# A change to a kernel

A Trainium2 kernel in raw Bass. Each change is traced through the code before it is run; then its result is given, and at the end why.

## The inputs

From the reference program:

~~~python
kernel_name = 'mk_audio_tower_d2_tok_audfeat256_r4_16f496'
~~~

The reference program's inputs, by name, type and shape:

~~~text
x: float32 [64, 375, 16]
L0_tok_W: float32 [64, 256]
L0_tok_b: float32 [64]
L0_tok_gamma: float32 [64]
L0_tok_beta: float32 [64]
L0_attn_Wq: float32 [64, 64]
L0_attn_bq: float32 [64]
L0_attn_Wk: float32 [64, 64]
L0_attn_bk: float32 [64]
L0_attn_Wv: float32 [64, 64]
L0_attn_bv: float32 [64]
L0_attn_Wl: float32 [64, 64]
L0_attn_bl: float32 [64]
L0_attn_gamma: float32 [64]
L0_attn_beta: float32 [64]
L0_ffn_router_w: float32 [32, 64]
L0_ffn_router_b: float32 [32]
L0_ffn_W1: float32 [32, 64, 16]
L0_ffn_b1: float32 [32, 16]
L0_ffn_W2: float32 [32, 16, 64]
L0_ffn_b2: float32 [32, 64]
L1_attn_kw1: float32 [64, 64]
L1_attn_kb1: float32 [64]
L1_attn_kw2: float32 [32, 64]
L1_attn_kb2: float32 [32]
L1_attn_qw1: float32 [64, 64]
L1_attn_qb1: float32 [64]
L1_attn_qw2: float32 [32, 64]
L1_attn_qb2: float32 [32]
L1_attn_vw: float32 [64, 64]
L1_attn_vb: float32 [64]
L1_ffn_sW1: float32 [64, 64]
L1_ffn_sb1: float32 [64]
L1_ffn_sW2: float32 [64, 128]
L1_ffn_sb2: float32 [128]
L1_ffn_sW3: float32 [128, 64]
L1_ffn_sb3: float32 [64]
L1_ffn_eW1: float32 [4, 64, 128]
L1_ffn_eb1: float32 [4, 128]
L1_ffn_eW2: float32 [4, 128, 64]
L1_ffn_eb2: float32 [4, 64]
L1_ffn_eW3: float32 [4, 64, 64]
L1_ffn_eb3: float32 [4, 64]
L1_ffn_gW: float32 [64, 4]
L1_ffn_gb: float32 [4]
~~~

## The kernel

This version passes the check below. Parts that the changes do not touch are left out, as marked.

~~~python
from contextlib import ExitStack
import numpy as np
import concourse.bass as bass
from concourse import mybir
B, SEQ, FEAT = 64, 375, 16
PATCH, STRIDE, D = 16, 8, 64
TOK = (SEQ - PATCH) // STRIDE + 1
BLOCKS = TOK + PATCH // STRIDE - 1
P = 128
HALVES = P // D
HB = B // HALVES
CHUNKS = 4
CB = HB // CHUNKS
CW = CB * TOK
PADW = CW + D - TOK
CJ = CB // 2
TT = 60
NT = CW // (2 * TT)
NE, NH = 32, 16
MT = NE * NH // P
KP = 32
SH1, SH2, EH1, EH2, EX = 64, 128, 128, 64, 4
BANKS = 8
BIG = 2.0 ** 100
EPS = 1e-5
PI = float(np.float32(np.pi))
# ... lines 27 to 29 left out
ALU = mybir.AluOpType
ACT = mybir.ActivationFunctionType
LN_EXP = "natural_log_exp_and_others"
AX = mybir.AxisListType
PACK = [
# ... lines 35 to 46 left out
COL, WIDTH = {}, dict(PACK)
# ... lines 48 to 51 left out
PACKW = _at
CUT1 = COL["mean"]
CUT2 = COL["router"]
HID_ACT, HID_DVE = (0, 1, 3, 5, 6), (2, 4, 7)
GT_AT, GATES_IN = 3, ((), (0, 1), (2,), (3,))
E1_ACT = ((0, 1, 3, 4, 5, 7), (0, 2, 4, 6), (0, 2, 4, 6), (0, 2, 4, 6))
RELU_ACT = 2
BN_AFTER = 1
OH_AT = 4
AHEAD = 2
def live(c):
    return 0 <= c < CHUNKS
def psum_plan():
    plan, uses, drains, release, count = {}, [0] * BANKS, [0] * BANKS, [0] * BANKS, 0
    readers = {"k": 2}
    def fill(tile, hold=8):
        nonlocal count
        b = release.index(min(release))
        after = drains[b] + readers.get(tile[0], 1)
        plan[tile] = (b, uses[b], drains[b], after)
        uses[b] += 1
        drains[b] = after
        release[b] = count + hold
        count += 1
# ... lines 76 to 90 left out
    for c in range(CHUNKS + 6):
# ... lines 92 to 98 left out
        if live(c - 1):
            fill(("moe", c - 1), 6)
        if live(c - 2):
            fill(("cen3", c - 2), 16)
# ... lines 103 to 134 left out
def audio_tower_kernel(nc, xblk, wpack, out):
    plan = psum_plan()
    each = range(CHUNKS)
    with ExitStack() as ctx:
        def sb(name, *free, dt=F32):
            return ctx.enter_context(nc.sbuf_tensor(name, [P, *free], dt))
        def sem(name):
            return ctx.enter_context(nc.semaphore(name))
        bank = [ctx.enter_context(nc.psum_tensor(f"bank{i}", [P, 512], F32)) for i in range(BANKS)]
        filled = [sem(f"filled{i}") for i in range(BANKS)]
        drained = [sem(f"drained{i}") for i in range(BANKS)]
        GT = CHUNKS * NT * HALVES
        W = sb("W", PACKW)
        X = sb("X", CHUNKS, HALVES, CB, BLOCKS)
# ... lines 149 to 190 left out
        xh, xl = (t[:, :, 0:CW].bitcast(F32R) for t in (e, q))
        lg = z[:, :, :].rearrange("p c n -> p (c n)")[:, 0:CHUNKS * NT * HALVES * NE].rearrange(
            "p (c g e) -> p c g e", c=CHUNKS, e=NE)
        hh, hlo = xs[:, 0, 0], xs[:, 0, 1]
        twice = hid[:, :, :, :].rearrange("p u i n -> p (u i n)")[:, 0:CHUNKS * CB * 2 * D].rearrange(
            "p (c g i m) -> p c g i m", c=CHUNKS, g=CB, i=2)
        k1, kf, q1, qf = x1, x1, e, e
        spent = X[:, :, :, :, :].rearrange("p c h b t -> p (c h b t)")[:, 0:2 * CHUNKS * CW]
        h1, h2 = (spent[:, i * CHUNKS * CW:(i + 1) * CHUNKS * CW].rearrange("p (c n) -> p c n", n=CW) for i in range(2))
        h3, x4, s1, s2, gT, res = h1, x1, z, (h0, h01), xs[:, 1, 0], h2
        ge = pT[:, :, :, :, :].rearrange("p c b h t -> p (c b h t)").rearrange("p (u i n) -> p u i n", u=2, i=4)
        e2 = diag[:, :, :, :, :].rearrange("p c b h t -> p (c b h t)").rearrange("p (u i n) -> p u i n", u=2, i=4)
        def w(name, lo=0, n=None, rows=slice(0, P)):
            n = WIDTH[name] if n is None else n
            return W[rows, COL[name] + lo:COL[name] + lo + n]
        x_loaded = [sem(f"x_loaded{c}") for c in each]
        w_loaded = [sem(f"w_loaded{i}") for i in range(3)]
        out_stored = sem("out_stored")
        CONSTANTS = 9
        constants = sem("constants")
        sq_ready = [sem(f"sq_ready{i}") for i in range(5)]
        ln_ready = [sem(f"ln_ready{i}") for i in range(5)]
        rstd_ready = [sem(f"rstd_ready{i}") for i in range(5)]
        y_step, y2_ready, h0_ready, h01_ready, h1_ready = (sem(n) for n in ("y_step", "y2_ready", "h0_ready", "h01_ready", "h1_ready"))
        max_ready, e_ready, sum_ready = sem("max_ready"), sem("e_ready"), sem("sum_ready")
        inv_ready = sem("inv_ready")
        p_ready = [sem(f"p{i}_ready") for i in range(2)]
        stats_ready, bn_step, bn_rstd, y_ready = (sem(n) for n in ("stats_ready", "bn_step", "bn_rstd", "y_ready"))
        route_step, oh_ready = [sem(f"route_step{c}") for c in each], sem("oh_ready")
        k_folded, q_folded, kf_ready, qf_ready = (sem(n) for n in ("k_folded", "q_folded", "kf_ready", "qf_ready"))
        weights_split, SPLITS1, SPLITS = sem("weights_split"), 7, 14
        xh_ready = sem("xh_ready")
        xl_ready = [sem(f"xl_ready{c}") for c in each]
        split_moved = [sem(f"split_moved{c}") for c in each]
        part_ready = sem("part_ready")
        gate_step, gate_exp, gp_ready = sem("gate_step"), sem("gate_exp"), sem("gp_ready")
        def ps(tile, rows=slice(0, P), n=CW):
            return bank[plan[tile][0]][rows, 0:n]
        def claim(pe, tile):
            b, use, before, _ = plan[tile]
            if use:
                pe.wait_ge(drained[b], before)
        def full(tile):
            return filled[plan[tile][0]]
        def arrived(eng, tile):
            b, use, _, _ = plan[tile]
            eng.wait_ge(filled[b], use + 1)
        def free(tile):
            return drained[plan[tile][0]]
        def evacuated(eng, tile):
            b, _, _, after = plan[tile]
            eng.wait_ge(drained[b], after)
        def y_wait(eng, c):
            eng.wait_ge(*((y_ready, c + 1) if c < RELU_ACT else (y2_ready, c - RELU_ACT + 1)))
        half = [slice(D * h, D * h + D) for h in range(HALVES)]
        block = ctx.enter_context(nc.Block())
        @block.sync
        def _(sp):
            sp.dma_start(W[:, 0:CUT1], wpack[:, 0:CUT1]).then_inc(w_loaded[0], 16)
            sp.dma_start(W[:, CUT1:CUT2], wpack[:, CUT1:CUT2]).then_inc(w_loaded[1], 16)
            for c in range(1, CHUNKS):
                sp.dma_start(X[:, c], xblk[:, c]).then_inc(x_loaded[c], 16)
            sp.dma_start(W[:, CUT2:PACKW], wpack[:, CUT2:PACKW]).then_inc(w_loaded[2], 16)
            for r in range(2):
                for c in each:
                    n = CHUNKS * r + c
                    if r:
                        arrived(sp, ("hid", c, HALVES * MT - 1))
                    for part, src, ready, count in ((0, xh, xh_ready, n + 1), (1, xl, xl_ready[c], r + 1)):
                        sp.wait_ge(ready, count)
                        for h in range(HALVES):
                            copies = 2 if r == 0 and part == 0 else 1
                            sp.dma_start(xs[half[part], 0:copies, h, c, :].bitcast(F32),
                                         src[half[h], c, :].bitcast(F32).rearrange("p (i n) -> p i n", i=1)
                                         .broadcast_to([D, copies, CW])).then_inc(split_moved[c], 16)
            for c in each:
                evacuated(sp, ("fin", c))
                sp.dma_start(out[:, c], res[:, c, :]).then_inc(out_stored, 16)
            sp.wait_ge(out_stored, 16 * CHUNKS)
        @block.tensor
        def _(pe):
            mm = nc.tensor.matmul
            def centre(i, src, c):
                t = (f"cen{i}", c)
                claim(pe, t)
                mm(ps(t), w("center"), src[:, c, 0:CW], start=True, stop=True).then_inc(full(t), 1)
            def centre_parts(i, c):
                t = (f"cen{i}", c)
                pe.wait_ge(weights_split, SPLITS)
                pe.wait_ge(part_ready, 2 * c + 2)
                claim(pe, t)
                mm(ps(t), center_r[:, :], hh[:, c, :], start=True, stop=False)
                mm(ps(t), center_r[:, :], hlo[:, c, :], start=False, stop=True).then_inc(full(t), 1)
            def variance(i, c):
                pe.wait_ge(sq_ready[i], c + 1)
                t = (f"var{i}", c)
                claim(pe, t)
                mm(ps(t), w("mean"), sq[:, c, :], start=True, stop=True).then_inc(full(t), 1)
            def values(t, x, weight):
                claim(pe, t)
                c = t[1]
                for b in range(CB):
                    j, s = b // 2, b % 2
                    last = mm(bank[plan[t][0]][half[s], j * P:j * P + P], x[:, c, b * TOK:b * TOK + D],
                              w(weight), start=True, stop=True)
                last.then_inc(full(t), 1)
            def products(t, stationary, diagonal):
                claim(pe, t)
                c = t[1]
                for b in range(CB):
                    j, s = b // 2, b % 2
                    last = mm(bank[plan[t][0]][half[s], 2 * j * TOK:2 * (j + 1) * TOK],
                              stationary[:, c, b * TOK:b * TOK + D], diagonal[:, c, b, :, :], start=True, stop=True)
                last.then_inc(full(t), 1)
            def weighted_values(t, pairs):
                claim(pe, t)
                c = t[1]
                for j in range(CJ):
                    for h in range(HALVES):
                        last = mm(bank[plan[t][0]][half[h], 2 * j * TOK:2 * (j + 1) * TOK],
                                  v[:, c, j, h, :], pairs[:, c, HALVES * j + h, :, :], start=True, stop=True)
                last.then_inc(full(t), 1)
            pe.wait_ge(w_loaded[0], 16)
            mm(bank[0][:, 0:2 * D], w("tokW"), w("center"), start=True, stop=True)
            mm(bank[0][:, 2 * D:2 * D + 1], w("center"), w("tokb"), start=True, stop=True).then_inc(full("setup"), 1)
            evacuated(pe, "setup")
            for s in range(CHUNKS + 9):
# ... lines 318 to 347 left out
                if live(s - 7):
                    c = s - 7
                    for i in range(2):
                        pe.wait_ge(p_ready[i], c + 1)
                    for j, n in enumerate(("pta", "ptb")):
                        claim(pe, (n, c))
                        for i in range(4):
# ... lines 355 to 392 left out
            def one_hot_rows(c):
                pe.wait_ge(oh_ready, c + 1)
                for h in range(HALVES):
                    t = ("oh", c, h)
                    claim(pe, t)
                    for u in range(NT):
                        last = mm(bank[plan[t][0]][half[1], 2 * u * TT:2 * (u + 1) * TT],
                                  onehot[:, c % 2, u, h].rearrange("p i e -> p (i e)"),
                                  ident_b[:, :].rearrange("p (s t) -> p s t", s=2)[:, :, 0:TT], start=True, stop=True)
                    last.then_inc(full(t), 1)
            def hidden(c, i):
                t = ("hid", c, i)
                claim(pe, t)
                mm(ps(t), w1s[:, 0, i % MT, :], xs[:, 0, i // MT, c, :], start=True, stop=False)
            def hidden_own(c, i):
                t = ("hid", c, i)
                mm(ps(t), w1s[:, 1, i % MT, :], xs[:, 1, i // MT, c, :], start=False, stop=True).then_inc(full(t), 1)
            for c in range(CHUNKS + 6):
# ... lines 411 to 425 left out
                if live(c - 1):
                    t = ("moe", c - 1)
                    claim(pe, t)
                    for h in range(HALVES):
# ... lines 430 to 434 left out
                               start=False, stop=(m == MT - 1))
                    last.then_inc(full(t), 1)
                if live(c - 2):
                    if c - 2 < CHUNKS - 1:
                        centre_parts(3, c - 2)
                    else:
                        evacuated(pe, ("moe", c - 2))
                        centre(3, h2, c - 2)
                if live(c - 3):
                    variance(3, c - 3)
                for n, behind in (("q1", 6), ("k1", 5)):
                    if live(c - behind):
                        t = (n, c - behind)
                        evacuated(pe, ("cen3", c - behind))
                        claim(pe, t)
                        mm(ps(t), w(n[0] + "w1"), x3[:, c - behind, 0:CW], start=True, stop=True).then_inc(full(t), 1)
                if c == 7:
                    values(("v3", 0), x3, "vw")
            for c in each:
                for n, first_layer, src in (("k2", "k1", k1), ("q2", "q1", q1)):
                    evacuated(pe, (first_layer, c))
                    claim(pe, (n, c))
                    mm(ps((n, c)), w(n[0] + "w2"), src[:, c, 0:CW], start=True, stop=True).then_inc(full((n, c)), 1)
            for c in range(1, CHUNKS):
                values(("v3", c), x3, "vw")
            for s in range(CHUNKS + 4):
                if live(s):
                    pe.wait_ge(kf_ready, s + 1)
                    pe.wait_ge(qf_ready, s + 1)
                    products(("st", s), kf, diag)
                if live(s - 1):
                    evacuated(pe, ("v3", s - 1))
                    evacuated(pe, ("st", s - 1))
                    weighted_values(("ret", s - 1), pT)
                if live(s - 2):
                    evacuated(pe, ("ret", s - 2))
                    centre(4, h3, s - 2)
                if live(s - 3):
                    variance(4, s - 3)
                if live(s - 4):
                    c = s - 4
                    evacuated(pe, ("cen4", c))
                    if c == 0:
                        claim(pe, "gate")
                    for i in range(2 * NT):
                        u, r = i // 2, i % 2
                        at0 = (c * NT + u) * HALVES * EX
                        last = mm(bank[plan["gate"][0]][half[r], at0:at0 + HALVES * EX], x4[:, c, i * TT:i * TT + D],
                                  w("gW"), start=True, stop=True)
                    if c == CHUNKS - 1:
                        last.then_inc(full("gate"), 1)
                    claim(pe, ("s1", c))
                    mm(ps(("s1", c)), w("sW1"), x4[:, c, 0:CW], start=True, stop=True).then_inc(full(("s1", c)), 1)
            for c in each:
                evacuated(pe, ("s1", c))
                for h, n in enumerate(("s2a", "s2b")):
                    claim(pe, (n, c))
                    mm(ps((n, c)), w("sW2", h * P, P), s1[:, c, :], start=True, stop=True).then_inc(full((n, c)), 1)
            for c in range(CHUNKS + 1):
                if c < CHUNKS:
                    pe.wait_ge(weights_split, SPLITS)
                    pe.wait_ge(split_moved[c], 128)
                    for i in range(HALVES * EX):
                        h, x = i // EX, i % EX
                        t = ("e1", c, i)
                        claim(pe, t)
                        mm(ps(t), e1s[:, 0, x, :], xs[:, 0, h, c, :], start=True, stop=False)
                        mm(ps(t), e1s[:, 1, x, :], xs[:, 0, h, c, :], start=False, stop=True).then_inc(full(t), 1)
                        if i == GT_AT:
# ... lines 504 to 512 left out
                if c:
# ... lines 514 to 525 left out
                        for pair in range(2):
                            i = 2 * h + pair
                            t = ("g", c - 1, i)
                            claim(pe, t)
                            mm(ps(t), gsel[:, i, :], gT[:, c - 1, :], start=True, stop=True).then_inc(full(t), 1)
                    t = ("fin", c - 1)
                    claim(pe, t)
                    mm(ps(t), b3s[:, :], gT[:, c - 1, :], start=True, stop=False)
                    for h, n in enumerate(("s2a", "s2b")):
                        evacuated(pe, (n, c - 1))
                        mm(ps(t, half[h]), w("sW3"), s2[h][:, c - 1, :], start=False, stop=False)
                    for pair in range(2):
                        for h in range(HALVES):
                            evacuated(pe, ("g", c - 1, 2 * h + pair))
                            last = mm(ps(t, half[h]), w("eW3", pair * D, D), ge[:, (c - 1) % 2, 2 * h + pair, :],
                                      start=False, stop=(pair == 1))
                    last.then_inc(full(t), 1)
        @block.scalar
        def _(act):
            f = nc.scalar.activation
            def square(i, tile, c, bias=0.0):
                arrived(act, (tile, c))
                f(sq[:, c, :], ps((tile, c)), ACT.Square, bias=bias).then_inc(sq_ready[i], 1)
            def log_variance(i, c):
                t = (f"var{i}", c)
                arrived(act, t)
                f(lnv[:, c, :], ps(t), ACT.Ln, bias=eps[:, 0:1]).then_inc(free(t), 1)
            def deviation(i, c):
                evacuated(act, (f"var{i}", c))
                f(rstd[:, c, :], lnv[:, c, :], ACT.Exp, scale=-0.5).then_inc(rstd_ready[i], 1)
            def split_hi(x, tile, c):
                evacuated(act, (tile, c))
                f(xh[:, c, :], x[:, c, 0:CW], ACT.Copy).then_inc(xh_ready, 1)
            act.dma_start(X[:, 0], xblk[:, 0]).then_inc(x_loaded[0], 16)
            def residual_hi(i, tile, h, c):
                evacuated(act, (tile, c))
                f(hh[:, c, :], h[:, c, :], ACT.Copy).then_inc(part_ready, 1)
            act.preload_act_table_set(LN_EXP)
            act.wait_ge(constants, 1)
            evacuated(act, "setup")
            for s in range(CHUNKS + 9):
                if live(s):
                    square(0, "tok", s, tokW[:, 2 * D:2 * D + 1])
                if live(s - 1):
                    log_variance(0, s - 1)
                if live(s - 1):
                    deviation(0, s - 1)
                if live(s - 2):
                    square(1, "cen1", s - 2)
                if live(s - 3):
                    log_variance(1, s - 3)
                if live(s - 3):
                    deviation(1, s - 3)
                if live(s - 4):
                    c = s - 4
                    act.wait_ge(w_loaded[1], 16)
                    arrived(act, ("q", c))
                    f(q[:, c, 0:CW], ps(("q", c)), ACT.Identity, bias=w("bq")).then_inc(free(("q", c)), 1)
                    act.wait_ge(constants, CONSTANTS)
                    arrived(act, ("k", c))
                    f(diag[half[1], c, :, 1, :], ps(("k", c), half[1]).rearrange("p (b t) -> p b t", t=TOK),
                      ACT.Identity, bias=w("bk", rows=half[1])).then_inc(free(("k", c)), 1)
                if live(s - 5):
                    c = s - 5
                    evacuated(act, ("s", c))
                    f(e[:, c, 0:CW], e[:, c, 0:CW], ACT.Exp, scale=1.0 / D).then_inc(e_ready, 1)
                    arrived(act, ("v", c))
                    f(v[:, c].rearrange("p j h d -> p (j h d)"), ps(("v", c), n=CB * D), ACT.Copy)\
                        .then_inc(free(("v", c)), 1)
                if live(s - 7):
                    c = s - 7
                    arrived(act, ("pta", c))
                    for r in range(2):
                        rows = slice(D * r, D * r + TOK)
                        last = f(pT[rows, c, 0:4, r, :],
                                 bank[plan[("pta", c)][0]][rows, :].rearrange("p (g s n) -> p g s n", s=2, n=D)[:, :, r, 0:TOK],
                                 ACT.Copy)
                    last.then_inc(free(("pta", c)), 1)
                if live(s - 9):
                    c = s - 9
                    act.wait_ge(stats_ready, c + 1)
                    f(hl[:, c, 0:CW], ps(("wl", c)), ACT.Identity, bias=w("bl")).then_inc(free(("wl", c)), 1)
            act.wait_ge(bn_step, 4)
            f(bn[:, 5:6], bank[plan["bn1"][0]][:, 1:2], ACT.Ln, bias=bn[:, 4:5]).then_inc(free("bn1"), 1)
            evacuated(act, "bn1")
            f(bn[:, 6:7], bn[:, 5:6], ACT.Exp, scale=-0.5).then_inc(bn_rstd, 1)
            act.wait_ge(bn_step, 6)
            for c in range(RELU_ACT):
                f(hl[:, c, 0:CW], hl[:, c, 0:CW], ACT.Relu, bias=bn[:, 8:9], scale=bn[:, 7:8]).then_inc(y_ready, 1)
            for s in range(CHUNKS + 4):
                if live(s):
                    square(2, "cen2", s)
                if live(s - 1):
                    log_variance(2, s - 1)
                    deviation(2, s - 1)
                if live(s - 2):
                    split_hi(x2, "cen2", s - 2)
            def route_rows(c):
                for h in range(HALVES):
                    t = ("oh", c, h)
                    arrived(act, t)
                    f(xs[half[1], 1, h, c, :], ps(t, half[1]), ACT.Copy).then_inc(free(t), 1)
            route_rows(0)
            for c in range(CHUNKS + 4):
                if 0 <= c - 2 < CHUNKS - 1:
                    residual_hi(3, "moe", h2, c - 2)
                if live(c):
                    if c >= 2:
                        arrived(act, ("moe", c - 2))
                    for i in HID_ACT:
                        t = ("hid", c, i)
                        arrived(act, t)
                        f(hid[:, c % 2, i, :], ps(t), ACT.Relu).then_inc(free(t), 1)
                        if i == OH_AT - 1 and live(c + 1):
                            route_rows(c + 1)
                if live(c - 2):
                    square(3, "cen3", c - 2)
                if live(c - 3):
                    log_variance(3, c - 3)
                    deviation(3, c - 3)
            act.preload_act_table(ACT.Tanh)
            for c in each:
                for n, dst in (("k1", k1), ("q1", q1)):
                    arrived(act, (n, c))
                    f(dst[:, c, 0:CW], ps((n, c)), ACT.Tanh, bias=w(n[0] + "b1")).then_inc(free((n, c)), 1)
            for c in each:
                for n, dst in (("k2", kf), ("q2", qf)):
                    arrived(act, (n, c))
                    f(dst[:, c, 0:CW], ps((n, c)), ACT.Tanh, bias=w(n[0] + "b2")).then_inc(free((n, c)), 1)
            act.preload_act_table(ACT.Sin)
            for c in each:
                act.wait_ge(k_folded, c + 1)
                f(kf[:, c, 0:CW], kf[:, c, 0:CW], ACT.Sin, bias=w("sbias"), scale=PI).then_inc(kf_ready, 1)
                act.wait_ge(q_folded, c + 1)
                for h in range(HALVES):
                    last = f(diag[half[h], c, :, h, :], qf[half[h], c, 0:CW].rearrange("p (b t) -> p b t", t=TOK),
                             ACT.Sin, bias=w("sbias", rows=half[h]), scale=PI)
                last.then_inc(qf_ready, 1)
            act.preload_act_table_set(LN_EXP)
            for s in range(2, CHUNKS + 4):
# ... lines 666 to 677 left out
            for c in each:
                for h, n in enumerate(("s2a", "s2b")):
                    arrived(act, (n, c))
                    f(s2[h][:, c, :], ps((n, c)), ACT.Relu, bias=w("sb2")).then_inc(free((n, c)), 1)
            act.wait_ge(gate_step, 17)
            f(gs[:, 5, :], gs[:, 4, :], ACT.Exp).then_inc(gate_exp, 1)
            for c in range(CHUNKS + 1):
                if c < CHUNKS:
                    if c >= 2:
                        arrived(act, ("e2", c - 2, 3))
                    for i in E1_ACT[c]:
# ... lines 689 to 691 left out
                        if i == 4 and c == 1:
                            t = ("gt", 0)
                            arrived(act, t)
                            f(gT[:, 0, :], ps(t), ACT.Copy).then_inc(free(t), 1)
                if c:
                    for i in range(4):
# ... lines 698 to 703 left out
        def _(pool):
            pool.memset(eps[:, :], EPS).then_inc(constants, 1)
            for t in (x1, q, e, x2):
                pool.memset(t[:, :, CW:PADW], 0.0).then_inc(constants, 1)
            pool.memset(twice[:, :, :, :, TOK:D].rearrange("p c g i m -> p (c g i) m"), 0.0).then_inc(constants, 1)
            for t in (diag, pT):
                pool.memset(t[:, :, :, :, :], 0.0).then_inc(constants, 1)
            pool.memset(gp[:, :, :, :].bitcast(F32), 0.0).then_inc(constants, 1)
            for c in each:
                pool.wait_ge(h0_ready, c + 1)
                evacuated(pool, ("cen1", c))
                pool.tensor_tensor(h01[:, c, :], h0[:, c, :], x1[:, c, 0:CW], ALU.add).then_inc(h01_ready, 1)
            for c in each:
                pool.wait_ge(inv_ready, c + 1)
                pool.tensor_tensor(twice[:, c, :, 1, 0:TOK], e[:, c, 0:CW].rearrange("p (g m) -> p g m", m=TOK),
                                   rinv[:, c, :].rearrange("p (g o) -> p g o", o=1).broadcast_to([P, CB, TOK]),
                                   ALU.mult).then_inc(p_ready[1], 1)
            pool.wait_ge(w_loaded[1], 16)
            pool.tensor_copy(ident_b[:, :], w("ident")).then_inc(weights_split, 1)
            pool.wait_ge(w_loaded[2], 16)
            n = 1
            def split_lo(x, c, count):
                pool.wait_ge(xh_ready, count)
                pool.tensor_tensor(xl[:, c, :], x[:, c, 0:CW], xh[:, c, :], ALU.subtract).then_inc(xl_ready[c], 1)
            for name, dst in (("W1", w1s[:, 0].rearrange("p m k -> p (m k)")),
                              ("M1", w1s[:, 1].rearrange("p m k -> p (m k)")),
                              ("B2", b2s[:, :, :].rearrange("p h m -> p (h m)")),
                              ("ident", ident_r), ("center", center_r), ("gsel", gsel), ("eW1", e1s), ("eB3", b3s[:, :])):
                if name == "ident":
                    assert n == SPLITS1
                    for c in each:
                        split_lo(x2, c, c + 1)
                src = w(name)
                if name in ("ident", "center", "gsel"):
                    flat = dst[:, :] if name != "gsel" else dst[:, :, :].rearrange("p i m -> p (i m)")
                    pool.tensor_copy(flat, src).then_inc(weights_split, 1)
                    n += 1
                elif name in ("W1", "M1", "B2", "eB3"):
                    pool.tensor_copy(dst, src).then_inc(weights_split, 1)
                    n += 1
                    for rows in {"W1": (), "M1": (half[0], slice(D + NE, P)), "B2": (slice(D + NE, P),), "eB3": (half[1],)}[name]:
                        pool.wait_ge(weights_split, n)
                        pool.tensor_tensor(dst[rows], w(name, rows=rows), dst[rows], ALU.subtract)\
                            .then_inc(weights_split, 1)
                        n += 1
                else:
                    hi, lo = (dst[:, i].rearrange("p x m -> p (x m)") for i in range(2))
                    pool.tensor_copy(hi, src).then_inc(weights_split, 1)
                    n += 1
                    pool.wait_ge(weights_split, n)
                    pool.tensor_tensor(lo, src, hi, ALU.subtract).then_inc(weights_split, 1)
                    n += 1
                pool.wait_ge(weights_split, n)
            assert n == SPLITS
            for c in range(CHUNKS - 1):
                pool.wait_ge(part_ready, 2 * c + 1)
                pool.tensor_tensor(hlo[:, c, :], h2[:, c, :], hh[:, c, :], ALU.subtract).then_inc(part_ready, 1)
            for c in each:
                split_lo(x4, c, CHUNKS + c + 1)
        @block.vector
        def _(dve):
            tt, ts, stt = nc.vector.tensor_tensor, nc.vector.tensor_scalar, nc.vector.scalar_tensor_tensor
            def across(column, n):
                return column.rearrange("p (g o) -> p g o", o=1).broadcast_to([column.shape[0], column.shape[1], n])
            def normalise(i, dst, c):
                dve.wait_ge(rstd_ready[i], c + 1)
                t = (f"cen{i}", c)
                tt(dst[:, c, 0:CW], ps(t), rstd[:, c, :], ALU.mult).then_inc(free(t), 1)
            arrived(dve, "setup")
            nc.vector.tensor_copy(tokW[:, :], bank[0][:, 0:2 * D + 1]).then_inc(free("setup"), 1)
            evacuated(dve, "setup")
            for s in range(CHUNKS + 10):
                if live(s - 1):
                    c = s - 1
                    dve.wait_ge(rstd_ready[0], c + 1)
                    t = ("tok", c)
                    stt(out=z[:, c, :], in0=ps(t), scalar=tokW[:, 2 * D:2 * D + 1], in1=rstd[:, c, :],
                        op0=ALU.add, op1=ALU.mult).then_inc(free(t), 1)
                    evacuated(dve, t)
                    ts(h0[:, c, :], z[:, c, :], w("tokg"), w("tokbeta"), ALU.mult, ALU.add).then_inc(h0_ready, 1)
                if live(s - 3):
                    normalise(1, x1, s - 3)
                if live(s - 4):
                    c = s - 4
                    dve.wait_ge(w_loaded[1], 16)
                    dve.wait_ge(constants, CONSTANTS)
                    arrived(dve, ("k", c))
                    ts(diag[half[0], c, :, 0, :], ps(("k", c), half[0]).rearrange("p (b t) -> p b t", t=TOK),
                       w("bk", rows=half[0]), None, ALU.add).then_inc(free(("k", c)), 1)
                if live(s - 5):
                    c = s - 5
                    arrived(dve, ("s", c))
                    scores = ps(("s", c)).rearrange("p (b m) -> p b m", b=CB)
                    nc.vector.reduce_max(mx[:, c, :], scores, AX.X).then_inc(max_ready, 1)
                    dve.wait_ge(max_ready, c + 1)
                    tt(e[:, c, 0:CW].rearrange("p (b m) -> p b m", b=CB), scores, across(mx[:, c, :], TOK),
                       ALU.subtract).then_inc(free(("s", c)), 1)
                if live(s - 6):
                    c = s - 6
                    ec = e[:, c, 0:CW].rearrange("p (b m) -> p b m", b=CB)
                    dve.wait_ge(e_ready, c + 1)
                    nc.vector.reduce_sum(rsum[:, c, :], ec, AX.X).then_inc(sum_ready, 1)
                    dve.wait_ge(sum_ready, c + 1)
                    nc.vector.reciprocal(rinv[:, c, :], rsum[:, c, :]).then_inc(inv_ready, 1)
                    dve.wait_ge(inv_ready, c + 1)
                    tt(twice[:, c, :, 0, 0:TOK], ec, across(rinv[:, c, :], TOK), ALU.mult).then_inc(p_ready[0], 1)
                if live(s - 7):
                    c = s - 7
                    arrived(dve, ("ptb", c))
                    for r in range(2):
                        rows = slice(D * r, D * r + TOK)
                        last = nc.vector.tensor_copy(
                            pT[rows, c, 4:8, r, :],
                            bank[plan[("ptb", c)][0]][rows, :].rearrange("p (g s n) -> p g s n", s=2, n=D)[:, :, r, 0:TOK])
# ... lines 818 to 822 left out
                if live(s - 9):
                    c = s - 9
                    arrived(dve, ("wl", c))
                    nc.vector.bn_stats(stats[:, c, :], ps(("wl", c))).then_inc(stats_ready, 1)
            dve.wait_ge(stats_ready, CHUNKS)
            nc.vector.bn_aggr(bn[:, 0:2], stats[:, :, :]).then_inc(bn_step, 1)
            arrived(dve, "bn1")
            mean = bank[plan["bn1"][0]][:, 0:1]
            tt(bn[:, 3:4], bn[:, 0:1], mean, ALU.subtract).then_inc(bn_step, 1)
            stt(out=bn[:, 2:3], in0=mean, scalar=-1.0, in1=w("bl"), op0=ALU.mult, op1=ALU.subtract).then_inc(bn_step, 1)
            dve.wait_ge(bn_step, 2)
            stt(out=bn[:, 4:5], in0=bn[:, 3:4], scalar=bn[:, 3:4], in1=eps[:, 0:1], op0=ALU.mult, op1=ALU.add)\
# ... lines 835 to 851 left out
            def logits(c):
                t = ("lg", c)
                arrived(dve, t)
                tt(lg[:, c].rearrange("p (u h) e -> p u (h e)", u=NT),
                   ps(t, n=NT * HALVES * NE).rearrange("p (u g) -> p u g", u=NT),
                   w("routerb").rearrange("p (o g) -> p o g", o=1).broadcast_to([P, NT, HALVES * NE]),
                   ALU.add).then_inc(free(t), 1)
            def largest(c):
                evacuated(dve, ("lg", c))
                nc.vector.reduce_max(lmx[:, c, :], lg[:, c], AX.X).then_inc(route_step[c], 1)
            def mark(c):
                dve.wait_ge(route_step[c], 1)
                tt(first[:, c], lg[:, c], across(lmx[:, c, :], NE), ALU.is_equal).then_inc(route_step[c], 1)
            def rank_marks(c):
                dve.wait_ge(route_step[c], 2)
                by_tile = first[:, c].rearrange("p (u h) e -> p u (h e)", u=NT)
                tt(by_tile, by_tile, w("rank").rearrange("p (o g) -> p o g", o=1).broadcast_to([P, NT, HALVES * NE]),
                   ALU.mult).then_inc(route_step[c], 1)
            def first_rank(c):
                dve.wait_ge(route_step[c], 3)
                nc.vector.reduce_max(lmx[:, c, :], first[:, c], AX.X).then_inc(route_step[c], 1)
            def one_hot(c):
                dve.wait_ge(route_step[c], 4)
                if c >= 2:
                    arrived(dve, ("oh", c - 2, 1))
                groups = NT * HALVES
                tt(onehot[:, c % 2].rearrange("p u h i e -> p (u h) i e"),
                   first[:, c].rearrange("p g (i e) -> p g i e", i=1).broadcast_to([P, groups, 2, NE]),
                   lmx[:, c, :].rearrange("p (g i e) -> p g i e", i=1, e=1).broadcast_to([P, groups, 2, NE]),
                   ALU.is_equal).then_inc(oh_ready, 1)
# ... lines 882 to 908 left out
            for c in range(CHUNKS + 4):
                if live(c):
                    if c >= 2:
                        arrived(dve, ("moe", c - 2))
                    for i in HID_DVE:
                        t = ("hid", c, i)
# ... lines 915 to 917 left out
                        one_hot(3)
                if live(c - 1):
                    t = ("moe", c - 1)
                    arrived(dve, t)
                    stt(out=h2[:, c - 1, :], in0=ps(t), scalar=0.0, in1=h1[:, c - 1, :],
                        op0=ALU.max, op1=ALU.add).then_inc(free(t), 1)
                if live(c - 3):
                    normalise(3, x3, c - 3)
            def layer1_values(c):
                t = ("v3", c)
                arrived(dve, t)
                tt(v[:, c].rearrange("p j h d -> p (j h d)"), ps(t, n=CB * D), w("vb"), ALU.add).then_inc(free(t), 1)
            layer1_values(0)
            for c in each:
                for n, folded, dst in (("k2", k_folded, kf), ("q2", q_folded, qf)):
                    evacuated(dve, (n, c))
                    stt(out=dst[:, c, 0:CW], in0=dst[:, c, 0:CW], scalar=w("fold"), in1=dst[:, c, 0:CW],
                        op0=ALU.mult, op1=ALU.min).then_inc(folded, 1)
            for c in range(1, CHUNKS):
                layer1_values(c)
            for s in range(CHUNKS + 4):
                if live(s):
                    t = ("st", s)
                    arrived(dve, t)
                    for r in range(2):
                        rows = slice(D * r, D * r + TOK)
                        last = tt(pT[rows, s, :, r, :], ps(t, rows).rearrange("p (g n) -> p g n", n=TOK),
                                  w("causal", rows=rows).rearrange("p (o n) -> p o n", o=1).broadcast_to([TOK, CB, TOK]),
                                  ALU.mult)
                    last.then_inc(free(t), 1)
                if live(s - 1):
                    t = ("ret", s - 1)
                    arrived(dve, t)
                    tt(h3[:, s - 1, :], ps(t), h2[:, s - 1, :], ALU.add).then_inc(free(t), 1)
                if live(s - 3):
                    normalise(4, x4, s - 3)
            arrived(dve, "gate")
            G = slice(0, P)
            tt(gl[G].rearrange("p (t h) e -> p t (h e)", h=HALVES),
               ps("gate", G, GT * EX).rearrange("p (t g) -> p t g", g=HALVES * EX),
               w("gb", rows=G).rearrange("p (o g) -> p o g", o=1).broadcast_to([P, GT // HALVES, HALVES * EX]),
               ALU.add).then_inc(free("gate"), 1)
            evacuated(dve, "gate")
            rank = w("grank", 0, EX, G).rearrange("p (o e) -> p o e", o=1).broadcast_to([P, GT, EX])
            nc.vector.reduce_max(gs[G, 0, :], gl[G], AX.X).then_inc(gate_step, 1)
            dve.wait_ge(gate_step, 1)
            tt(gl[G], gl[G], across(gs[G, 0, :], EX), ALU.subtract).then_inc(gate_step, 1)
            dve.wait_ge(gate_exp, 1)
            nc.vector.reduce_sum(gs[G, 1, :], ga[G], AX.X).then_inc(gate_step, 1)
            dve.wait_ge(gate_step, 3)
            nc.vector.reciprocal(gs[G, 2, :], gs[G, 1, :]).then_inc(gate_step, 1)
            dve.wait_ge(gate_step, 4)
            tt(ga[G], ga[G], across(gs[G, 2, :], EX), ALU.mult).then_inc(gate_step, 1)
            dve.wait_ge(gate_step, 5)
            nc.vector.reduce_max(gs[G, 0, :], ga[G], AX.X).then_inc(gate_step, 1)
            dve.wait_ge(gate_step, 6)
            tt(gc[G], ga[G], across(gs[G, 0, :], EX), ALU.is_equal).then_inc(gate_step, 1)
            dve.wait_ge(gate_step, 7)
            tt(gc[G], gc[G], rank, ALU.mult).then_inc(gate_step, 1)
            dve.wait_ge(gate_step, 8)
            nc.vector.reduce_max(gs[G, 3, :], gc[G], AX.X).then_inc(gate_step, 1)
            dve.wait_ge(gate_step, 9)
            tt(gm1[G], gc[G], across(gs[G, 3, :], EX), ALU.is_equal).then_inc(gate_step, 1)
            dve.wait_ge(gate_step, 10)
            stt(out=gl[G], in0=gm1[G], scalar=-2.0, in1=ga[G], op0=ALU.mult, op1=ALU.add).then_inc(gate_step, 1)
            dve.wait_ge(gate_step, 11)
            nc.vector.reduce_max(gs[G, 1, :], gl[G], AX.X).then_inc(gate_step, 1)
            dve.wait_ge(gate_step, 12)
            tt(gc[G], gl[G], across(gs[G, 1, :], EX), ALU.is_equal).then_inc(gate_step, 1)
            dve.wait_ge(gate_step, 13)
            tt(gc[G], gc[G], rank, ALU.mult).then_inc(gate_step, 1)
            dve.wait_ge(gate_step, 14)
            nc.vector.reduce_max(gs[G, 3, :], gc[G], AX.X).then_inc(gate_step, 1)
            dve.wait_ge(gate_step, 15)
            tt(gm2[G], gc[G], across(gs[G, 3, :], EX), ALU.is_equal).then_inc(gate_step, 1)
            tt(gs[G, 4, :], gs[G, 1, :], gs[G, 0, :], ALU.subtract).then_inc(gate_step, 1)
            dve.wait_ge(gate_exp, 2)
            ts(gs[G, 6, :], gs[G, 5, :], 1.0, None, ALU.add).then_inc(gate_step, 1)
            dve.wait_ge(gate_step, 18)
            nc.vector.reciprocal(gs[G, 2, :], gs[G, 6, :]).then_inc(gate_step, 1)
            dve.wait_ge(gate_step, 19)
            tt(gs[G, 7, :], gs[G, 5, :], gs[G, 2, :], ALU.mult).then_inc(gate_step, 1)
# ... lines 1000 to 1008 left out
            gates = gates.rearrange("p t (r g) -> p t r g", r=1).broadcast_to([P, CHUNKS * NT, 2, HALVES * EX])
            nc.vector.tensor_copy(hi, gates).then_inc(gate_step, 1)
            dve.wait_ge(gate_step, 24)
            tt(lo, gates, hi, ALU.subtract).then_inc(gp_ready, 1)
            for c in range(CHUNKS + 1):
                if c < CHUNKS:
                    if c >= 2:
                        arrived(dve, ("e2", c - 2, 3))
                    for i in range(HALVES * EX):
# ... lines 1018 to 1022 left out
                        if i == 5 and c:
                            t = ("gt", c)
                            arrived(dve, t)
                            nc.vector.tensor_copy(gT[:, c, :], ps(t)).then_inc(free(t), 1)
                if c:
                    for i in range(4):
# ... lines 1029 to 1033 left out
                    arrived(dve, t)
                    stt(out=res[:, c - 1, :], in0=ps(t), scalar=w("sb3"), in1=h3[:, c - 1, :],
                        op0=ALU.add, op1=ALU.add).then_inc(free(t), 1)
def pack_weights(a):
    pack = np.zeros((P, PACKW), np.float32)
    def put(name, block, row=0, lo=0):
        pack[row:row + block.shape[0], COL[name] + lo:COL[name] + lo + block.shape[1]] = block
    def both(name, block):
        for h in range(HALVES):
            put(name, block, D * h, block.shape[1] * h)
    def column(name, vec, lo=0):
        for r in range(0, P, len(vec)):
            put(name, vec[:, None], r, lo)
# ... lines 1047 to 1060 left out
    pack[:, COL["avg"]:COL["avg"] + P] = np.tile(np.float32(0.5) * eye, (2, 2))
    put("ident", np.eye(P, dtype=np.float32))
    both("router", a["L0_ffn_router_w"].T)
    put("routerb", np.tile(a["L0_ffn_router_b"], (P, HALVES)))
    put("rank", np.tile(np.arange(NE, 0, -1, dtype=np.float32), (P, HALVES)))
# ... lines 1066 to 1078 left out
    for n in "kq":
        both(n + "w1", a[f"L1_attn_{n}w1"].T)
        both(n + "w2", np.tile(a[f"L1_attn_{n}w2"].T, (1, 2)))
# ... lines 1082 to 1084 left out
    put("vb", np.tile(a["L1_attn_vb"], (P, CB)))
# ... lines 1086 to 1091 left out
    put("gb", np.tile(a["L1_ffn_gb"], (P, HALVES)))
    put("grank", np.tile(np.arange(EX, 0, -1, dtype=np.float32), (P, HALVES)))
# ... lines 1094 to 1113 left out
def kernel(**inputs):
# ... lines 1115 to 1120 left out
    args = [nc.dram_tensor(n, v.shape, F32, kind="ExternalInput").ap() for n, v in arrays.items()]
    out = nc.dram_tensor("out", (P, CHUNKS, CW), F32, kind="ExternalOutput").ap()
# ... lines 1123 to 1127 left out
~~~

## The check

Each version is built for the chip and then run in the instruction-level simulator with its race detector on. The run must end, and the outputs must be finite and agree with the reference within bounds. A version can fail by a data race, a semaphore race, a deadlock, NaN or inf, wrong values, a read of memory that it has not written, or a refusal by the build. The simulator fills memory that was never written with NaN and refuses most reads of bytes that still belong to an earlier tile.

## Change 1, to the kernel above

~~~diff
--- before.py
+++ after.py
@@ -222,7 +222,7 @@
         xh_ready = sem("xh_ready")
         xl_ready = [sem(f"xl_ready{c}") for c in each]
         split_moved = [sem(f"split_moved{c}") for c in each]
-        part_ready = sem("part_ready")
+        part_ready = [sem(f"part_ready{i}") for i in range(2)]
         gate_step, gate_exp, gp_ready = sem("gate_step"), sem("gate_exp"), sem("gp_ready")
         def ps(tile, rows=slice(0, P), n=CW):
             return bank[plan[tile][0]][rows, 0:n]
@@ -277,7 +277,7 @@
             def centre_parts(i, c):
                 t = (f"cen{i}", c)
                 pe.wait_ge(weights_split, SPLITS)
-                pe.wait_ge(part_ready, 2 * c + 2)
+                pe.wait_ge(part_ready[i - 3], 2 * c + 2)
                 claim(pe, t)
                 mm(ps(t), center_r[:, :], hh[:, c, :], start=True, stop=False)
                 mm(ps(t), center_r[:, :], hlo[:, c, :], start=False, stop=True).then_inc(full(t), 1)
@@ -466,7 +466,9 @@
                     evacuated(pe, ("v3", s - 1))
                     evacuated(pe, ("st", s - 1))
                     weighted_values(("ret", s - 1), pT)
-                if live(s - 2):
+                if 0 <= s - 2 < CHUNKS - 1:
+                    centre_parts(4, s - 2)
+                elif s - 2 == CHUNKS - 1:
                     evacuated(pe, ("ret", s - 2))
                     centre(4, h3, s - 2)
                 if live(s - 3):
@@ -557,9 +559,6 @@
                 evacuated(act, (tile, c))
                 f(xh[:, c, :], x[:, c, 0:CW], ACT.Copy).then_inc(xh_ready, 1)
             act.dma_start(X[:, 0], xblk[:, 0]).then_inc(x_loaded[0], 16)
-            def residual_hi(i, tile, h, c):
-                evacuated(act, (tile, c))
-                f(hh[:, c, :], h[:, c, :], ACT.Copy).then_inc(part_ready, 1)
             act.preload_act_table_set(LN_EXP)
             act.wait_ge(constants, 1)
             evacuated(act, "setup")
@@ -628,7 +627,8 @@
             route_rows(0)
             for c in range(CHUNKS + 4):
                 if 0 <= c - 2 < CHUNKS - 1:
-                    residual_hi(3, "moe", h2, c - 2)
+                    evacuated(act, ("moe", c - 2))
+                    f(hh[:, c - 2, :], h2[:, c - 2, :], ACT.Copy).then_inc(part_ready[0], 1)
                 if live(c):
                     if c >= 2:
                         arrived(act, ("moe", c - 2))
@@ -755,9 +755,10 @@
                     n += 1
                 pool.wait_ge(weights_split, n)
             assert n == SPLITS
-            for c in range(CHUNKS - 1):
-                pool.wait_ge(part_ready, 2 * c + 1)
-                pool.tensor_tensor(hlo[:, c, :], h2[:, c, :], hh[:, c, :], ALU.subtract).then_inc(part_ready, 1)
+            for i, h in enumerate((h2, h3)):
+                for c in range(CHUNKS - 1):
+                    pool.wait_ge(part_ready[i], 2 * c + 1)
+                    pool.tensor_tensor(hlo[:, c, :], h[:, c, :], hh[:, c, :], ALU.subtract).then_inc(part_ready[i], 1)
             for c in each:
                 split_lo(x4, c, CHUNKS + c + 1)
         @block.vector
@@ -949,6 +950,9 @@
                     t = ("ret", s - 1)
                     arrived(dve, t)
                     tt(h3[:, s - 1, :], ps(t), h2[:, s - 1, :], ALU.add).then_inc(free(t), 1)
+                    if s - 1 < CHUNKS - 1:
+                        evacuated(dve, t)
+                        nc.vector.tensor_copy(hh[:, s - 1, :], h3[:, s - 1, :]).then_inc(part_ready[1], 1)
                 if live(s - 3):
                     normalise(4, x4, s - 3)
             arrived(dve, "gate")
~~~

### Trace

1. The hunks in order.
   - `part_ready` becomes two semaphores, indexed 0 and 1.
   - `centre_parts` waits on `part_ready[i - 3]` at `2 * c + 2`.
   - On PE, layer-4 centring for chunks 0 to 2 uses `centre_parts(4, ...)`. Chunk 3 keeps `evacuated` of `("ret", 3)` and `centre(4, h3, 3)`.
   - `residual_hi` is deleted on ACT.
   - Its body goes inline, with `part_ready[0]`, reading `h2` and writing `hh`.
   - Pool runs the `hlo` subtraction twice, over `h2` with index 0 and `h3` with index 1.
   - DVE copies `h3` to `hh` for chunks 0 to 2, incrementing `part_ready[1]`.

2. Sizes: TOK = 359 // 8 + 1 = 45, CB = 8, CW = 360. A `cen4` tile takes 360 of the bank's 512 fp32 columns. The change allocates no SBUF, only one more semaphore. The full semaphore total cannot be formed because some lines are left out.

3. Inline ACT code: for c = 2, 3, 4 it does `evacuated(act, ("moe", c - 2))` and the Copy into `hh[:, c - 2, :]`, which is what the deleted helper did. The guard `0 <= c - 2 < CHUNKS - 1` gives chunks 0, 1, 2. No other printed call to `residual_hi` remains. This part is equivalent.

4. Count on `part_ready[0]`: ACT's copy 0 raises it to 1. Could ACT's copy 1 raise it to 2 before Pool's subtraction 0? After copy 0, in the same trip, ACT runs `square(3, "cen3", 0)`, which does `arrived(act, ("cen3", 0))`. That tile is filled only by `centre_parts(3, 0)`, which waits for `part_ready[0]` at 2. ACT therefore cannot reach copy 1 until Pool has added its increment. The middle chunk repeats this: copy 1 gives 3, Pool gives 4, and `cen3` 1 arrives before copy 2. The last pair gives 5 and 6. The alternation is enforced, so the thresholds 1, 3, 5 and 2, 4, 6 are sound here.

5. New write of `hh` by DVE: who last read chunk c of it? PE read it in `centre_parts(3, c)`, and Pool read it in the first subtraction. DVE earlier ran `normalise(3, x3, c)` behind `rstd_ready[3]`. That follows `var3`, which follows `sq_ready[3]`, which follows `arrived` of `cen3`. PE's fill of `cen3` itself followed Pool's increment. Both old reads precede the DVE copy, which closes this overwrite.

6. Source of that copy: `tt(h3[:, s - 1, :], ...)` increments `free(t)`, and `evacuated(dve, t)` then waits for it before `tensor_copy`. The Trainium skill's Vector engine page says a same-engine read after write needs a semaphore, and this wait supplies it. Both operands are SBUF, and `hh` is within `xs`, which already takes engine-written operands for matmuls. The copy covers 128 partitions and 360 elements.

7. Second subtraction on Pool: it reads `h3` and `hh` after `part_ready[1]` reaches `2 * c + 1`. For c = 0 the threshold is 1, and only DVE's copy 0 can supply that first increment. The old PE read of `hlo[:, 0, :]` was closed through the `cen3` chain of step 5. The first trip is ordered on its inputs.

8. Does the alternation of step 4 also hold on `part_ready[1]`? The wanted values are DVE 1, Pool 2, DVE 3, Pool 4, DVE 5, Pool 6. DVE by hand:
   - s = 0: `arrived` `st` 0, mask.
   - s = 1: `arrived` `st` 1, mask; `arrived` `ret` 0, `h3` 0, copy 0, increment.
   - s = 2: `arrived` `st` 2, mask; `arrived` `ret` 1, `h3` 1, copy 1, increment. `live(s - 3)` is false.
   - s = 3: `arrived` `st` 3; `arrived` `ret` 2, copy 2, increment; only then `normalise(4, x4, 0)`, the first DVE line reading `cen4` 0.

9. PE by hand, to see whether it holds DVE back. At s = 2 it issues `products(("st", 2), ...)`, then `weighted_values(("ret", 1), pT)`, and only afterwards `centre_parts(4, 0)`. The fills DVE needs for copy 1, `st` 2 and `ret` 1, both come before PE's wait on `part_ready[1]` at 2. Their waits are on `kf_ready`, `qf_ready`, `v3`, `st` and bank drains. Could a bank claim of `ret` 1 carry a dependence on Pool's subtraction 0? `cen4` 0 is the first tile depending on it, and it is filled later in PE order, so an earlier claim cannot await its drain. The left-out bank planner does not alter this order.

10. Consequence with numbers: DVE's copy 0 gives 1 and Pool starts subtraction 0. Nothing orders DVE's copy 1 with Pool's completion. If DVE finishes first, the value is 2 while `hlo[:, 0, :]` is still being written. PE's `wait_ge` at 2 passes on DVE's increment instead of Pool's. The same wait can be met by either increment: a semaphore race. The matmul reading `hlo[:, 0, :]` is then a data race too, as a consequence of the weak wait.

11. Does another wait cover PE for chunk 0? `weights_split` at 14 is long past; `claim` concerns the bank only. The removed `evacuated(pe, ("ret", s - 2))` would prove only `h3`, not `hlo`. Nothing printed closes it. Thresholds for chunk 1 are loose as well: 4 may be reached by three DVE copies and one Pool subtraction, with subtraction 1 unfinished.

12. Remaining places: could SP's round-1 DMA overwrite `xs[:, 0, h, c, :]` early? It waits for splits of `x4`, derived after `cen4` c, so the PE reads are past. Pool's later `split_lo(x4, ...)` comes after all `h3` subtractions, which wait on nothing from the expert phase, so no waiting cycle appears. Chunk 3 still reads `h3` directly after `evacuated` of `ret` 3. The ACT-side square and deviation of layer 4 are partly left out and do not order DVE's first two copies.

13. Weighing: the first fault met is the shared counter `part_ready[1]`, where DVE runs ahead of Pool and unordered increments can satisfy PE's wait. The missing order exists on every schedule; whether stale `hlo` is actually read depends on timing. The semaphore report is forecast ahead of the data race that follows from it.

Verdict before the run: it fails with a semaphore race (chance of passing: 5 in 100).

### Result

The version failed with a semaphore race.

~~~text
SemaphoreRace: DVE (I-2087) increments semaphore 175:part_ready1 from 2 to 3 and is not ordered after PE (I-864)'s wait for it >= 2, which can be met by Pool (I-1789) (incremented it to 2) and also by this update: on hardware the wait may pass after either.
~~~

## Trying a fix

Step 10 found it: semaphore 175 is `part_ready[1]`; DVE I-2087 is copy 1 (2 to 3), Pool I-1789 subtraction 0 (to 2), PE I-864 chunk 0's wait. A repair must give PE a count raised by Pool alone; separate semaphores keep DVE free to run ahead.

~~~diff
--- before.py
+++ after.py
@@ -224,4 +224,5 @@
         split_moved = [sem(f"split_moved{c}") for c in each]
         part_ready = [sem(f"part_ready{i}") for i in range(2)]
+        low_ready = [sem(f"low_ready{i}") for i in range(2)]
         gate_step, gate_exp, gp_ready = sem("gate_step"), sem("gate_exp"), sem("gp_ready")
         def ps(tile, rows=slice(0, P), n=CW):
@@ -278,5 +279,5 @@
                 t = (f"cen{i}", c)
                 pe.wait_ge(weights_split, SPLITS)
-                pe.wait_ge(part_ready[i - 3], 2 * c + 2)
+                pe.wait_ge(low_ready[i - 3], c + 1)
                 claim(pe, t)
                 mm(ps(t), center_r[:, :], hh[:, c, :], start=True, stop=False)
@@ -758,6 +759,6 @@
             for i, h in enumerate((h2, h3)):
                 for c in range(CHUNKS - 1):
-                    pool.wait_ge(part_ready[i], 2 * c + 1)
-                    pool.tensor_tensor(hlo[:, c, :], h[:, c, :], hh[:, c, :], ALU.subtract).then_inc(part_ready[i], 1)
+                    pool.wait_ge(part_ready[i], c + 1)
+                    pool.tensor_tensor(hlo[:, c, :], h[:, c, :], hh[:, c, :], ALU.subtract).then_inc(low_ready[i], 1)
             for c in each:
                 split_lo(x4, c, CHUNKS + c + 1)
~~~

Each counter now has one producer, whose increments come in order: ACT or DVE raises `part_ready`, Pool raises `low_ready`. PE's wait at `c + 1` proves subtraction c, and through Pool's own wait the copy into `hh`. Two more semaphores are needed; index 175 leaves likely room below 256. The remaining risks are a fault hidden behind this one and layer-4 rounding near a gate tie. Both look small, since layer 3 already uses the same split. Chance of passing: 88 in 100.

The patched version passed the check.

The pass confirms that Pool's own count on `low_ready` orders both layers' centring in the simulator; the patched version was not run on a chip. It cures the fault, keeps the change whole and costs two semaphores; index 0, already safe, moved along untested alone. The cause's "must give PE a count raised by Pool alone" is too strong: a DVE wait for subtraction c before copy c + 1 would also supply the order.

## Why change 1 failed

The rule that decides the case is this: a wait for a count must not be meetable by an increment ordered neither after that wait nor after the increments it counted.

On `part_ready[0]`, as on the single `part_ready` before the change, the same shape is safe, because ACT's `square(3, "cen3", c)` stands before the next copy and depends on PE's centring, hence on Pool.

By the code a chip could be harmed too: engines run in parallel, and if copy 1 completes before Pool's subtraction 0, PE may read an unfinished `hlo[:, 0, :]`.

The trace in hindsight. The forecast was right, in kind and in place. Steps 8 to 10 decided it and hold: DVE reaches copy 1 before its first line that depends on `cen4` 0. Step 4's alternation agrees with a message that names only `part_ready1`. Step 9's remark on bank claims rested partly on the left-out planner, and step 12 on left-out ACT lines. The run settles that copy 1 is unordered with PE's wait. The data race that step 10 expects to follow was not reported in that run, and the patched version passes without one, since `low_ready[1]` is raised by Pool alone.

To carry over. When more than one engine raises a counter, check that each increment a wait does not count is ordered after that wait or after the increments that the wait counts; here ACT's `square` gave that order and DVE's loop did not.
